# A change to a kernel

A Trainium2 kernel in raw Bass. Each change is traced through the code before it is run; then its result is given, and at the end why.

## The inputs

The reference program's inputs, by name, type and shape:

~~~text
L0_attn_x: float32 [8, 512, 256]
L0_attn_sf_w: float32 [256, 256]
L0_attn_sf_b: float32 [256]
L0_attn_mask: float32 [256, 256]
L0_attn_wq: float32 [256, 256]
L0_attn_bq: float32 [256]
L0_attn_wk: float32 [256, 256]
L0_attn_bk: float32 [256]
L0_attn_wv: float32 [256, 256]
L0_attn_bv: float32 [256]
L0_attn_wo: float32 [256, 256]
L0_attn_bo: float32 [256]
L0_attn_ff1_w: float32 [1024, 256]
L0_attn_ff1_b: float32 [1024]
L0_attn_ff2_w: float32 [256, 1024]
L0_attn_ff2_b: float32 [256]
L0_attn_g1: float32 [256]
L0_attn_b1: float32 [256]
L0_attn_g2: float32 [256]
L0_attn_b2: float32 [256]
L0_attn_g3: float32 [256]
L0_attn_b3: float32 [256]
L0_ffn_centroids: float32 [8, 256]
L0_ffn_ln_g: float32 [8, 256]
L0_ffn_ln_b: float32 [8, 256]
L0_ffn_w1: float32 [8, 1024, 256]
L0_ffn_b1: float32 [8, 1024]
L0_ffn_w2: float32 [8, 256, 1024]
L0_ffn_b2: float32 [8, 256]
~~~

## The kernel

This version passes the check below. Parts that the changes do not touch are left out, as marked.

~~~python
from contextlib import ExitStack
import concourse.bass as bass
from concourse import mybir
ALU = mybir.AluOpType
ACT = mybir.ActivationFunctionType
AX = mybir.AxisListType
F32 = mybir.dt.float32
BF16 = mybir.dt.bfloat16
I32 = mybir.dt.int32
U32 = mybir.dt.uint32
P = 128
NB, S, H = 8, 512, 256
NT = S // P
KD = H // P
NH, D = 16, 16
FF = 4 * H
FM = FF // P
NG = 4
NE = 8
N_TOK = NB * S
N_SLOT = (N_TOK + NE * (P - 1)) // P
XW = H + 4
EPS = 1e-5
UN = 3
assert N_SLOT % UN == 0
C_G1, C_B1, C_G2, C_B2, C_G3, C_B3, C_BQ, C_BK, C_F1B, C_ME, C_MO = 0, 2, 4, 6, 8, 10, 12, 14, 16, 24, 25
NCOL = 26
NCON = 2 * P + S + 2 * NT * NE + NT
NSLC = NE * 32 + NE * NE + N_SLOT * NE + N_SLOT
E_G, E_B, E_B1, E_B2 = 0, 2, 4, 12
EW = 12 + H
class Signal:
    def __init__(self, sem, per, step=1, ahead=0):
        self.sem, self.per, self.step, self.ahead = sem, per, step, ahead
    def inc(self, ins):
        return ins.then_inc(self.sem, self.step)
    def wait(self, eng, rnd, k=None):
        k = self.per if k is None else k
        value = rnd * (self.per * self.step) + (k + self.ahead) * self.step
        if isinstance(value, int) and value <= 0:
            return
        eng.wait_ge(self.sem, value)
class Chain:
    def __init__(self, eng, sem, per, ahead=0):
        self.eng, self.sem, self.per, self.k, self.ahead = eng, sem, per, 0, ahead
    def begin(self, rnd):
        self.rnd, self.k = rnd, self.ahead
    def link(self, ins):
        self.k += 1
        ins.then_inc(self.sem, 1)
        self.eng.wait_ge(self.sem, self.rnd * self.per + self.k)
    def end(self):
        assert self.k == self.per + self.ahead, (self.k, self.per)
def build(nc, x, sfw, sfm, wq, wk, wv, wo, ff1, ff2, cent, rows, cols, consts, slotc, w1, w2, epack, out):
    xs_dram = nc.dram_tensor("token_store", (N_TOK + P, XW), F32, kind="Internal").ap()
    table = nc.dram_tensor("slot_table", ((NE + 1) * N_TOK, 1), I32, kind="Internal").ap()
    ctx = ExitStack()
    with ctx:
        def sb(name, shape, dt=F32, stack=ctx):
            return stack.enter_context(nc.sbuf_tensor(name, shape, dt))
        def signal(name, per, step=1, ahead=0):
            return Signal(ctx.enter_context(nc.semaphore(name)), per, step, ahead)
        ps = ctx.enter_context(nc.psum_tensor("ps", [P, 8, 512], F32))
# ... lines 64 to 99 left out
def phase_1(nc, stack, signal, sb_, ps, g):
    def sb(name, shape, dt=F32):
        return sb_(name, shape, dt, stack)
    con, slc, nhalf, ident, tri_u, causal = g["con"], g["slc"], g["nhalf"], g["ident"], g["tri_u"], g["causal"]
    x, xs_dram, table = g["x"], g["xs_dram"], g["table"]
# ... lines 105 to 109 left out
    woT = sb("woT", [P, KD, H])
    ff1T = sb("ff1T", [P, KD, FF])
    ff2T = sb("ff2T", [P, FM, H])
    centT = sb("centT", [P, KD, NE])
    rowb = sb("rowb", [P, 4, H])
    col = sb("col", [P, NCOL])
    triu_b = sb("triu_b", [P, P], BF16)
    ones_b = sb("ones_b", [P, P], BF16)
    padid = sb("padid", [P, (NE + 1) * N_TOK // P], I32)
    zrow = sb("zrow", [P, XW])
    parts, at = {}, 0
    for name, size in (("xin", NT * H), ("xkf", NT * H), ("x1", NT * H), ("xh", NT * H), ("xT", KD * S), ("qT", KD * S),
                       ("kT", KD * 2 * S), ("vA", NT * NH * 32), ("att", 2 * 4 * S), ("num", S), ("ctxt", NT * H)):
        parts[name] = g["arena"][:, at:at + size]
        at += size
    assert at <= NE * FM * H
    def tiles(name):
        return parts[name].rearrange("p (t h) -> p t h", h=H)
    xin = tiles("xin")
    xkf = tiles("xkf")
    x1 = tiles("x1")
    xh = tiles("xh")
    ctxt = tiles("ctxt")
    xT = parts["xT"].rearrange("p (k s) -> p k s", k=KD)
    qT = parts["qT"].rearrange("p (k s) -> p k s", k=KD)
    kT = parts["kT"].rearrange("p (k g s) -> p k g s", k=KD, g=2)
    vA = parts["vA"].rearrange("p (t h c) -> p t h c", t=NT, h=NH)
    att = parts["att"].rearrange("p (b f s) -> p b f s", b=2, f=4)
    num = parts["num"]
    x2 = sb("x2", [P, NT, H])
    den = sb("den", [P, NT, 4])
    rden = sb("rden", [P, NT, 4])
    xh3 = sb("xh3", [P, NT, H])
    xT3 = sb("xT3", [P, KD, S])
    hT = sb("hT", [P, FM, S])
    ctxT = hT[:, 0:KD, :]
    sfM = hT[:, 0, :].rearrange("p (k h) -> p k h", k=KD)
    r2 = sb("r2", [P, NT, H])
    x4 = sb("x4", [P, NT, XW])
    x4T = xT3
# ... lines 150 to 160 left out
    cnt, til, end = sb("cnt", [1, NE]), sb("til", [1, NE]), sb("end", [1, NE])
    stats = {w: sb(f"st_{w}", [P, NT, 6]) for w in ("ln1", "ln2", "ln3", "ln4")}
    mv = {w: sb(f"mv_{w}", [P, NT, 2]) for w in stats}
    rstd = {w: sb(f"rs_{w}", [P, NT]) for w in stats}
    s_load, s_load_a, s_load_f = g["s_load"], g["s_load_a"], g["s_load_f"]
    spare, eps4 = g["spare"], g["eps4"]
    s_const = signal("s_const", 2)
    s_fill = signal("s_fill", 3)
    s_x = signal("s_x", 1, 16)
    s_pa = signal("s_pa", 1)
    s_pb = signal("s_pb", 1)
    s_var = {w: signal(f"s_var_{w}", 1) for w in stats}
    s_eps = {w: signal(f"s_eps_{w}", 1) for w in stats}
    s_rs = {w: signal(f"s_rs_{w}", 1) for w in stats}
    s_xh = {w: signal(f"s_xh_{w}", 1) for w in stats}
    s_T = {w: signal(f"s_T_{w}", 2) for w in stats}
    s_Te = {w: signal(f"s_Te_{w}", 1) for w in stats}
    s_Td = {w: signal(f"s_Td_{w}", 1) for w in stats}
    s_sf = signal("s_sf", 2)
    s_x1 = signal("s_x1", 2)
    s_xb2 = signal("s_xb2", 1)
    s_q = signal("s_q", 2)
    s_k = signal("s_k", 2)
    s_v = signal("s_v", 2)
    s_qe = signal("s_qe", 2)
    s_ke = signal("s_ke", 2)
    s_ve = signal("s_ve", 2)
    STEPS = NG * NT
    s_s = signal("s_s", STEPS)
    s_sa = signal("s_sa", STEPS)
    s_sm = signal("s_sm", STEPS)
    s_sd = signal("s_sd", STEPS)
    s_av = signal("s_av", STEPS)
    s_num = signal("s_num", NG)
    s_ct = signal("s_ct", NG)
    s_ctx = signal("s_ctx", NG)
    s_cT = signal("s_cT", 2)
    s_cTa = signal("s_cTa", 1)
    s_cTd = signal("s_cTd", 1)
    s_wo = signal("s_wo", 2)
    s_x2 = signal("s_x2", 2)
    s_r2 = signal("s_r2", 1)
    s_f1 = signal("s_f1", FM)
    s_f1e = signal("s_f1e", FM)
    s_f2 = signal("s_f2", 2)
    s_r3 = signal("s_r3", 2)
    s_af = signal("s_af", 1)
    s_afe = signal("s_afe", 1)
# ... lines 209 to 212 left out
    sem_cm = g["ctx"].enter_context(nc.semaphore("chain_main"))
    sem_cf = g["ctx"].enter_context(nc.semaphore("chain_ffn"))
    sem_cr = g["ctx"].enter_context(nc.semaphore("chain_route"))
    sem_ct = g["ctx"].enter_context(nc.semaphore("chain_table"))
    sem_cp = g["ctx"].enter_context(nc.semaphore("chain_pool"))
    LAST_FILL = 12
    PER_MAIN = 3 + 2 * NG
    PER_FFN = 6 + NT
    PER_RANK = 3
    def row(k):
        return rowb[:, k, :].unsqueeze(1).broadcast_to([P, NT, H])
    def statistics(who, eng, b, w, src, chain):
        if who == "dve":
            for t in range(NT):
                last = eng.bn_stats(stats[w][:, t, :], src[:, t, 0:H])
            chain.link(last)
            eng.tensor_copy(spare[:, 1:2], spare[:, 0:1])
            for t in range(NT):
                last = eng.bn_aggr(mv[w][:, t, :], stats[w][:, t, :])
            s_var[w].inc(last)
        elif who == "pool":
            s_var[w].wait(eng, b)
            s_eps[w].inc(eng.tensor_tensor(rstd[w][:, :], mv[w][:, :, 1], eps4[:, 0:NT], ALU.add))
            s_eps[w].wait(eng, b)
            s_rs[w].inc(eng.tensor_tensor(rstd[w][:, :], rstd[w][:, :], nhalf[:, 0:NT], ALU.pow))
    def normalise(who, eng, b, w, src, dst, ready):
        if who == "dve":
            ready(eng)
            s_rs[w].wait(eng, b)
            for t in range(NT):
                last = eng.tensor_scalar(dst[:, t, 0:H], src[:, t, 0:H], mv[w][:, t, 0:1], rstd[w][:, t:t + 1],
                                         ALU.subtract, ALU.mult)
            s_xh[w].inc(last)
    def transposes(who, eng, b, w, src, dst, banks, gc=None, bc=None, second="act", free=None):
        if who == "pe":
            s_xh[w].wait(eng, b)
            if free:
                free(eng)
            for kd in range(KD):
                for t in range(NT):
                    last = eng.transpose(ps[:, banks[kd], t * P:(t + 1) * P], src[:, t, kd * P:(kd + 1) * P], ident)
                s_T[w].inc(last)
            return
        for kd, owner, sig in ((0, "act", s_Te[w]), (1, second, s_Td[w])):
            if who != owner:
                continue
            s_T[w].wait(eng, b, kd + 1)
            o, i = dst[:, kd, :], ps[:, banks[kd], :]
            if owner == "act":
                if gc is None:
                    sig.inc(eng.activation(o, i, ACT.Copy))
                else:
                    sig.inc(eng.activation(o, i, ACT.Identity, bias=col[:, bc + kd:bc + kd + 1],
                                           scale=col[:, gc + kd:gc + kd + 1]))
            elif gc is None:
                sig.inc(eng.tensor_copy(o, i))
            else:
                sig.inc(eng.tensor_scalar(o, i, col[:, gc + kd:gc + kd + 1], col[:, bc + kd:bc + kd + 1],
                                          ALU.mult, ALU.add))
    def load_x(who, eng, b):
        if who == "sp":
            s_pa.wait(eng, b - 1)
            s_pb.wait(eng, b - 1)
            s_xh["ln1"].wait(eng, b - 1)
            s_x.inc(eng.dma_start(xin[:, :, :], x[bass.ds(b * S, S), :].rearrange("(t p) h -> p t h", p=P)))
    def load_w1(who, eng, b):
        if who == "sp":
            g["s_w1"].inc(eng.dma_start(g["w1_sb"][:, bass.ds(b * (KD * FF), KD * FF)],
                                        g["w1"][bass.ds(b * P, P), :]))
    def pre_a(who, eng, b):
        if who == "pool":
            s_x.wait(eng, b)
            s_xh["ln2"].wait(eng, b - 1)
            s_pa.inc(eng.tensor_tensor(x1[:, :, :], xin[:, :, :], row(0), ALU.add))
    def pre_b(who, eng, b):
        if who == "pool":
            s_r2.wait(eng, b - 1)
            s_pb.inc(eng.tensor_tensor(xkf[:, :, :], xin[:, :, :], row(2), ALU.add))
    def ln1(who, eng, b, chain):
        if who == "dve":
            s_x.wait(eng, b)
        statistics(who, eng, b, "ln1", xin, chain)
        normalise(who, eng, b, "ln1", xin, xh, lambda e: s_T["ln2"].wait(e, b - 1))
    def ln1_T(who, eng, b):
        def free(e):
            s_sa.wait(e, b - 1)
        if who == "act":
            s_v.wait(eng, b - 1)
        transposes(who, eng, b, "ln1", xh, xT, (0, 1), C_G1, C_B1, "act", free)
    def sf(who, eng, b):
        if who == "pe":
            s_Te["ln1"].wait(eng, b)
            s_Td["ln1"].wait(eng, b)
            s_sd.wait(eng, b - 1)
            for t in range(NT):
                for kd in range(KD):
                    last = eng.matmul(ps[:, 2 + t // 2, (t % 2) * H:(t % 2) * H + H], xT[:, kd, t * P:(t + 1) * P],
                                      sfT[:, kd, :], start=kd == 0, stop=kd == KD - 1)
                if t % 2:
                    s_sf.inc(last)
        elif who == "dve":
            s_pa.wait(eng, b)
            for i in range(2):
                s_sf.wait(eng, b, i + 1)
                v = x1[:, 2 * i:2 * i + 2, :]
                s_x1.inc(eng.tensor_tensor(v, ps[:, 2 + i, :].rearrange("p (t h) -> p t h", t=2), v, ALU.add))
            s_x1.wait(eng, b)
    def pre2(who, eng, b):
        if who == "pool":
            s_x1.wait(eng, b)
            s_xh["ln3"].wait(eng, b - 1)
            s_r2.wait(eng, b - 1)
            s_xb2.inc(eng.tensor_tensor(x2[:, :, :], x1[:, :, :], row(1), ALU.add))
    def ln2(who, eng, b, chain):
        statistics(who, eng, b, "ln2", x1, chain)
        normalise(who, eng, b, "ln2", x1, xh, lambda e: s_T["ln1"].wait(e, b))
    def ln2_T(who, eng, b):
        def free(e):
            s_cTa.wait(e, b - 1)
            s_cTd.wait(e, b - 1)
        if who in ("act", "dve"):
            s_sf.wait(eng, b)
        transposes(who, eng, b, "ln2", xh, xT, (0, 1), C_G2, C_B2, "dve", free)
    def queries_keys(who, eng, b):
        if who == "pe":
            if isinstance(b, int) and b == 0:
                s_load_a.wait(eng, 0)
            s_Te["ln2"].wait(eng, b)
            s_Td["ln2"].wait(eng, b)
            for w, b0, sig in ((wqT, 2, s_q), (wkT, 4, s_k)):
                if b0 == 2:
                    s_x1.wait(eng, b)
                else:
                    s_x2.wait(eng, b - 1)
                for m in range(KD):
                    for kd in range(KD):
                        last = eng.matmul(ps[:, b0 + m, :], w[:, kd, m * P:(m + 1) * P], xT[:, kd, :],
                                          start=kd == 0, stop=kd == KD - 1)
                    sig.inc(last)
        elif who == "act":
            s_s.wait(eng, b - 1)
            for m in range(KD):
                s_q.wait(eng, b, m + 1)
                s_qe.inc(eng.activation(qT[:, m, :], ps[:, 2 + m, :], ACT.Identity, bias=col[:, C_BQ + m:C_BQ + m + 1]))
        elif who == "dve":
            s_s.wait(eng, b - 1)
            for m in range(KD):
                s_k.wait(eng, b, m + 1)
                for par, mask in ((0, C_ME), (1, C_MO)):
                    last = eng.tensor_scalar(kT[:, m, par, :], ps[:, 4 + m, :], col[:, C_BK + m:C_BK + m + 1],
                                             col[:, mask:mask + 1], ALU.add, ALU.mult)
                s_ke.inc(last)
    def values(who, eng, b):
        if who == "pe":
            for t in range(NT):
                if t == 2:
                    s_pos.wait(eng, b - 2)
                for kd in range(KD):
                    last = eng.matmul(ps[:, t // 2, (t % 2) * H:(t % 2) * H + H], xT[:, kd, t * P:(t + 1) * P],
                                      wvT[:, kd, :], start=kd == 0, stop=kd == KD - 1)
                if t % 2:
                    s_v.inc(last)
        elif who == "dve":
            s_av.wait(eng, b - 1)
            for i in range(2):
                s_v.wait(eng, b, i + 1)
                for j in range(2):
                    last = eng.tensor_tensor(vA[:, 2 * i + j, :, 0:D],
                                             ps[:, i, j * H:(j + 1) * H].rearrange("p (h d) -> p h d", h=NH),
                                             rowb[:, 3, :].rearrange("p (h d) -> p h d", h=NH), ALU.add)
                s_ve.inc(last)
    def scores(who, eng, b, n):
        gt, gp, kt = n // 8, (n // 4) % 2, n % 4
        q0, w = kt * P, S - kt * P
        buf = n % 2
        if who == "pe":
            if n == 0:
                s_qe.wait(eng, b)
                s_ke.wait(eng, b)
                s_ve.wait(eng, b)
            else:
                s_sa.wait(eng, b, n)
                s_sd.wait(eng, b, n)
            for s in range(4):
                r = slice(32 * s, 32 * s + 32)
                last = eng.matmul(ps[:, s, q0:S], kT[r, gt, gp, q0:q0 + P], qT[r, gt, q0:S], start=True, stop=True)
            s_s.inc(last)
        elif who == "act":
            s_s.wait(eng, b, n + 1)
            s_av.wait(eng, b, n - 1)
            s_sa.inc(eng.activation(att[:, buf, 0:2, q0:S], ps[:, 0:2, q0:S], ACT.Relu))
        elif who == "pool":
            s_sa.wait(eng, b, n + 1)
            v = att[:, buf, 0:2, q0:q0 + P]
            s_sm.inc(eng.tensor_tensor(v, v, causal[:, 0:P].unsqueeze(1).broadcast_to([P, 2, P]), ALU.mult))
        elif who == "dve":
            s_s.wait(eng, b, n + 1)
            s_av.wait(eng, b, n - 1)
            for s in (2, 3):
                last = eng.scalar_tensor_tensor(out=att[:, buf, s, q0:S], in0=ps[:, s, q0:S], scalar=0.0,
                                                in1=causal[:, 0:w], op0=ALU.max, op1=ALU.mult)
            s_sd.inc(last)
    def weigh(who, eng, b, n):
        if who != "pe":
            return
        gt, gp, kt = n // 8, (n // 4) % 2, n % 4
        q0, buf = kt * P, n % 2
        s_sm.wait(eng, b, n + 1)
        s_sd.wait(eng, b, n + 1)
        if n == 0:
            s_ke.wait(eng, b)
        elif kt == 0:
            s_num.wait(eng, b, n // 4)
        for s in range(4):
            head = 8 * gt + 2 * s + gp
            last = eng.matmul(ps[32 * s:32 * s + 32, 4, q0:S], vA[:, kt, head, :], att[:, buf, s, q0:S],
                              start=kt == 0, stop=kt == NT - 1)
        s_av.inc(last)
    def group_out(who, eng, b, grp, chain):
        gt, gp = grp // 2, grp % 2
        if who == "act":
            s_av.wait(eng, b, 4 * grp + 4)
            if grp == 0:
                s_ct.wait(eng, b - 1)
            else:
                s_ct.wait(eng, b, grp)
            s_num.inc(eng.activation(num[:, :], ps[:, 4, :], ACT.Copy))
        elif who == "pe":
            s_num.wait(eng, b, grp + 1)
            if grp:
                s_ctx.wait(eng, b, grp)
            for t in range(NT):
                last = eng.transpose(ps[:, 5, t * P:(t + 1) * P], num[:, t * P:(t + 1) * P], ident)
            s_ct.inc(last)
        elif who == "dve":
            s_ct.wait(eng, b, grp + 1)
            v = ps[:, 5, :].rearrange("p (t s c) -> p t s c", t=NT, s=4)
            chain.link(eng.tensor_scalar(den[:, :, :], v[:, :, :, D], 1e-9, None, ALU.add))
            chain.link(eng.reciprocal(rden[:, :, :], den[:, :, :]))
            if grp == 0:
                s_cT.wait(eng, b - 1)
            o = ctxt[:, :, :].rearrange("p t (g s q d) -> p g q t s d", g=2, s=4, q=2)
            for t in range(NT):
                last = eng.tensor_tensor(o[:, gt, gp, t], v[:, t, :, 0:D],
                                         rden[:, t, :].unsqueeze(2).broadcast_to([P, 4, D]), ALU.mult)
            s_ctx.inc(last)
    def ctx_T(who, eng, b, ffn, next_x):
        if who == "pe":
            s_ctx.wait(eng, b)
            if next_x:
                s_Te["ln1"].wait(eng, b + 1)
                s_Td["ln1"].wait(eng, b + 1)
            else:
                s_sa.wait(eng, b)
            for kd in range(KD):
                for t in range(NT):
                    last = eng.transpose(ps[:, kd, t * P:(t + 1) * P], ctxt[:, t, kd * P:(kd + 1) * P], ident)
                s_cT.inc(last)
        elif who in ("act", "dve"):
            kd = 0 if who == "act" else 1
            s_cT.wait(eng, b, kd + 1)
            if ffn:
                s_f2.wait(eng, b - 1)
            else:
                s_const.wait(eng, 0)
            if who == "act":
                s_cTa.inc(eng.activation(ctxT[:, 0, :], ps[:, 0, :], ACT.Copy))
            else:
                s_cTd.inc(eng.tensor_copy(ctxT[:, 1, :], ps[:, 1, :]))
    def proj_o(who, eng, b):
        if who == "pe":
            s_cTa.wait(eng, b)
            s_cTd.wait(eng, b)
            for t in range(NT):
                for kd in range(KD):
                    last = eng.matmul(ps[:, 4 + t // 2, (t % 2) * H:(t % 2) * H + H], ctxT[:, kd, t * P:(t + 1) * P],
                                      woT[:, kd, :], start=kd == 0, stop=kd == KD - 1)
                if t % 2:
                    s_wo.inc(last)
        elif who == "dve":
            s_xb2.wait(eng, b)
            for i in range(2):
                s_wo.wait(eng, b, i + 1)
                v = x2[:, 2 * i:2 * i + 2, :]
                s_x2.inc(eng.tensor_tensor(v, ps[:, 4 + i, :].rearrange("p (t h) -> p t h", t=2), v, ALU.add))
            s_x2.wait(eng, b)
    def residual2(who, eng, b):
        if who == "pool":
            s_x2.wait(eng, b)
            s_xh["ln4"].wait(eng, b - 1)
            s_r2.inc(eng.tensor_tensor(r2[:, :, :], xkf[:, :, :], x2[:, :, :], ALU.add))
    def ln3(who, eng, b, chain, between):
        statistics(who, eng, b, "ln3", x2, chain)
        between()
        normalise(who, eng, b, "ln3", x2, xh3, lambda e: s_T["ln3"].wait(e, b - 1))
    def ln3_T(who, eng, b):
        def free(e):
            s_afe.wait(e, b - 1)
            s_Td["ln4"].wait(e, b - 1)
        if who in ("act", "dve"):
            s_af.wait(eng, b - 1)
        transposes(who, eng, b, "ln3", xh3, xT3, (6, 7), C_G3, C_B3, "act", free)
    def ffn1(who, eng, b, m):
        if who == "pe":
            if m == 0:
                s_Te["ln3"].wait(eng, b)
                s_Td["ln3"].wait(eng, b)
            if m >= 2:
                s_f1e.wait(eng, b, m - 1)
# ... lines 522 to 524 left out
            s_f1.inc(last)
        elif who == "act":
            s_f1.wait(eng, b, m + 1)
            if m == 0:
                s_f2.wait(eng, b - 1)
                s_wo.wait(eng, b)
            s_f1e.inc(eng.activation(hT[:, m, :], ps[:, 6 + m % 2, :], ACT.Relu,
                                     bias=col[:, C_F1B + m:C_F1B + m + 1]))
    def ffn2(who, eng, b, t, half):
        if who == "pe":
            if t == 0 and half == 0:
                s_f1e.wait(eng, b)
            for m in range(4 * half, 4 * half + 4):
                last = eng.matmul(ps[:, 6 + t // 2, (t % 2) * H:(t % 2) * H + H], hT[:, m, t * P:(t + 1) * P],
                                  ff2T[:, m, :], start=m == 0, stop=m == FM - 1)
            if t % 2 and half:
                s_f2.inc(last)
        elif who == "dve" and t % 2 and half:
            i = t // 2
            s_f2.wait(eng, b, i + 1)
            s_r2.wait(eng, b)
            v = r2[:, 2 * i:2 * i + 2, :]
            s_r3.inc(eng.tensor_tensor(v, ps[:, 6 + i, :].rearrange("p (t h) -> p t h", t=2), v, ALU.add))
            if i:
                s_r3.wait(eng, b)
    def ln4(who, eng, b, chain):
        statistics(who, eng, b, "ln4", r2, chain)
        normalise(who, eng, b, "ln4", r2, x4, lambda e: (s_xstore.wait(e, b - 1), s_T["ln4"].wait(e, b - 1)))
    def ln4_T(who, eng, b):
        def free(e):
            s_r3.wait(e, b)
        transposes(who, eng, b, "ln4", x4, x4T, (6, 7), None, None, "dve", free)
    def affinity(who, eng, b, chain):
        if who == "pe":
            s_Te["ln4"].wait(eng, b)
            s_Td["ln4"].wait(eng, b)
            for t in range(NT):
                for kd in range(KD):
                    last = eng.matmul(ps[:, 6, t * NE:(t + 1) * NE], x4T[:, kd, t * P:(t + 1) * P], centT[:, kd, :],
                                      start=kd == 0, stop=kd == KD - 1)
            s_af.inc(last)
        elif who == "dve":
            s_af.wait(eng, b)
            s_rk.wait(eng, b - 1)
            d8 = g["desc8"].rearrange("p (t e) -> p t e", t=NT)
            s_afe.inc(eng.tensor_copy(aff[:, :, :], ps[:, 6, 0:NT * NE].rearrange("p (t e) -> p t e", t=NT)))
            s_afe.wait(eng, b)
            chain.link(eng.tensor_reduce(x4[:, :, H], aff[:, :, :], AX.X, ALU.max))
            chain.link(eng.tensor_tensor(ohf[:, :, :], aff[:, :, :],
                                         x4[:, :, H].unsqueeze(2).broadcast_to([P, NT, NE]), ALU.is_equal))
            chain.link(eng.tensor_tensor(ohf[:, :, :], ohf[:, :, :], d8, ALU.mult))
            chain.link(eng.tensor_reduce(amax2[:, :], ohf[:, :, :], AX.X, ALU.max))
            chain.link(eng.tensor_copy(cum[:, 0, :], cum[:, NT, :]))
            s_oh.inc(eng.tensor_tensor(oh[:, :, :], ohf[:, :, :],
                                       amax2[:, :].unsqueeze(2).broadcast_to([P, NT, NE]), ALU.is_equal))
            s_oh.wait(eng, b)
            for t in range(NT):
                chain.link(eng.tensor_tensor(cum[:, t + 1, :], cum[:, t, :], oh[:, t, :], ALU.add))
        elif who == "sp":
            s_oh.wait(eng, b)
            s_xstore.inc(eng.dma_start(xs_dram[bass.ds(b * S, S), :].rearrange("(t p) c -> p t c", p=P), x4[:, :, :]))
    def rank(who, eng, b, chain):
        if who == "pe":
            eng.wait_ge(sem_cf, b * PER_FFN + PER_FFN)
# ... lines 589 to 605 left out
    def scatter_ids(who, eng, b):
        if who == "pool":
            for t in range(NT):
                s_scat[t].wait(eng, b - 1)
            s_pos.wait(eng, b)
            eng.tensor_tensor(spare[:, 3:4], spare[:, 2:3], spare[:, 2:3], ALU.add)
            for t in range(NT):
                s_scat[t].inc(eng.indirect_dma_start(
                    out=table, out_offset=bass.IndirectOffsetOnAxis(ap=posi[:, t:t + 1], axis=0),
                    in_=toki[:, t:t + 1], in_offset=None))
    def iteration(who, eng, i, main, ffn, rk, chains, next_x):
        cm, cf, cr = chains.get("m"), chains.get("f"), chains.get("r")
# ... lines 618 to 623 left out
        dve_only, not_dve = ("dve", None) if who == "dve" else (None, who)
        units = []
        if ffn:
            units = [lambda m=m: ffn1(who, eng, f, m) for m in range(FM)]
            units += [lambda t=t, h=h: ffn2(who, eng, f, t, h) for t in range(NT) for h in range(2)]
        def fill(count):
            for unit in units[:count]:
                unit()
            del units[:count]
        if main:
            if next_x:
                load_x(who, eng, i + 1)
            load_w1(who, eng, i)
            pre2(who, eng, i)
            queries_keys(who, eng, i)
        if rk:
            rank(who, eng, i - 2, cr)
            scatter_ids(who, eng, i - 2)
        if ffn:
            ln3_T(who, eng, f)
        if main:
            values(who, eng, i)
            fill(2)
            for n in range(STEPS + 1):
                if n < STEPS:
                    scores(who, eng, i, n)
                if n:
                    weigh(who, eng, i, n - 1)
                if n and n % 4 == 0:
                    group_out(act_only, eng, i, n // 4 - 1, cm)
                if n % 4 == 1 and n > 1 and n < STEPS:
                    group_out(others, eng, i, n // 4 - 1, cm)
                if n == 8 and next_x:
                    ln1(who, eng, i + 1, cm)
                    pre_a(who, eng, i + 1)
                if ffn and n == LAST_FILL + 1:
                    assert not units
                    ln4(who, eng, f, cf)
                fill(1 if n else 2)
            if ffn:
                ln4_T(who, eng, f)
            if next_x:
                ln1_T(who, eng, i + 1)
            group_out(others, eng, i, NG - 1, cm)
            if next_x:
                sf(who, eng, i + 1)
            ctx_T(who, eng, i, ffn, next_x)
            if ffn:
                affinity(not_dve, eng, f, cf)
            proj_o(not_dve, eng, i)
            if next_x:
                ln2(who, eng, i + 1, cm)
                ln2_T(who, eng, i + 1)
            proj_o(dve_only, eng, i)
            ln3(who, eng, i, cm, lambda: ffn and affinity(dve_only, eng, f, cf))
            residual2(who, eng, i)
            if next_x:
                pre_b(who, eng, i + 1)
        else:
            fill(len(units))
            ln4(who, eng, f, cf)
            ln4_T(who, eng, f)
            affinity(who, eng, f, cf)
            if who == "dve":
                cr.end()
                cr.begin(f)
            rank(who, eng, f, cr)
            scatter_ids(who, eng, f)
        if who == "dve":
            if main:
                if not next_x:
                    cm.k += 2
                cm.end()
            if ffn:
                cf.end()
            if rk:
                cr.end()
    def run(who, eng):
        chains = {}
        if who == "dve":
            chains = {"m": Chain(eng, sem_cm, PER_MAIN), "f": Chain(eng, sem_cf, PER_FFN),
                      "r": Chain(eng, sem_cr, PER_RANK)}
            chains["m"].begin(0)
        cm = chains.get("m")
        ln1(who, eng, 0, cm)
        pre_a(who, eng, 0)
        pre_b(who, eng, 0)
        ln1_T(who, eng, 0)
        sf(who, eng, 0)
        ln2(who, eng, 0, cm)
        ln2_T(who, eng, 0)
        if who == "dve":
            cm.ahead = cm.k
        iteration(who, eng, 0, True, False, False, chains, True)
        if who == "pe":
            s_load_f.wait(eng, 0)
# ... lines 720 to 726 left out
    def load_w2(eng):
        s_wo.wait(eng, NB - 1)
        s_num.wait(eng, NB - 1)
        s_x2.wait(eng, NB - 1)
        s_r2.wait(eng, NB - 1)
        for e in range(NE):
            g["s_w2"].inc(eng.dma_start(g["arena"][:, e * FM * H:(e + 1) * FM * H], g["w2"][e * P:(e + 1) * P, :]))
    with nc.Block() as block:
        @block.sync
        def _(eng):
            load_x("sp", eng, 0)
            for sig, d, src in ((s_load, con[:, :], g["consts"]), (s_load, col[:, :], g["cols"]),
                                (s_load, sfT[:, :, :], g["sfw"]), (s_load, sfM[:, :, :], g["sfm"]),
                                (s_load, rowb[:, :, :], g["rows"]),
# ... lines 741 to 772 left out
        def _(eng):
            s_load.wait(eng, 0)
            run("act", eng)
        @block.tensor
        def _(eng):
            s_load.wait(eng, 0)
            s_const.wait(eng, 0)
            s_fill.wait(eng, 0)
            run("pe", eng)
            s_cnt.inc(eng.matmul(ps[0:1, 0, 0:NE], ones_b[:, 0:1], cum[:, NT, :], start=True, stop=True))
        @block.vector
        def _(eng):
            eng.memset(spare[:, 0:2], 0.0)
            s_load.wait(eng, 0)
            s_fill.wait(eng, 0)
            eng.tensor_copy(triu_b[:, :], tri_u)
            s_pos.inc(eng.tensor_copy(tokf[:, :], g["tok0"]))
            s_const.inc(eng.tensor_tensor(sfT[:, :, :], sfT[:, :, :], sfM[:, :, :], ALU.mult))
            s_const.inc(eng.tensor_copy(ohf[:, :, :], g["desc8"].rearrange("p (t e) -> p t e", t=NT)))
            s_const.wait(eng, 0)
            run("dve", eng)
            s_load_f.wait(eng, 0)
            s_cnt.wait(eng, 0)
            ch = Chain(eng, sem_ct, 0)
# ... lines 797 to 806 left out
            t8 = tmp[:, 0:NE * 32].rearrange("p (e k) -> p e k", e=NE)
            ch.link(eng.tensor_tensor(t8, cnt[:, :].unsqueeze(2).broadcast_to([1, NE, 32]), k128, ALU.is_gt))
            ch.link(eng.tensor_reduce(til[:, :], t8, AX.X, ALU.add))
            t8 = tmp[:, 0:NE * NE].rearrange("p (e f) -> p e f", e=NE)
            ch.link(eng.tensor_tensor(t8, til[:, :].unsqueeze(1).broadcast_to([1, NE, NE]), le, ALU.mult))
            ch.link(eng.tensor_reduce(end[:, :], t8, AX.X, ALU.add))
            ind = tmp[:, 0:N_SLOT * NE].rearrange("p (j e) -> p j e", e=NE)
            eb = end[:, :].unsqueeze(1).broadcast_to([1, N_SLOT, NE])
            tabf = g["tabf"]
            ch.link(eng.tensor_tensor(ind, eb, jj, ALU.is_le))
# ... lines 817 to 828 left out
def phase_2(nc, stack, signal, sb_, ps, g):
    def sb(name, shape, dt=F32):
        return sb_(name, shape, dt, stack)
# ... lines 832 to 835 left out
    R = range(UN)
# ... lines 837 to 862 left out
    def wait(eng, n, m, u, ago=0):
        sg[n].wait(eng, m, u + 1 - ago)
    def wait_d(eng, d, m, u, ago=0):
        k = u - ago
        d[k % UN].wait(eng, m + k // UN)
    def at(m, u, ahead):
        k = u + ahead
        return m + k // UN, k % UN
    def fetch_ids(who, eng, m, u):
        if who == "sp":
            j = m * UN + u
            wait(eng, "ids2", m, u, UN)
            wait_d(eng, d_xg, m, u, UN)
            row = eng.value_load(tab[0:1, bass.ds(j + N_SLOT, 1)], min_val=0, max_val=NE * N_TOK)
            d_ids[u].inc(eng.dma_start(ids[u][:, :], table[bass.ds(row, P), :]))
    def fetch_ep(who, eng, m, u):
        if who == "sp":
            j = m * UN + u
            wait(eng, "y", m, u, UN)
            wait(eng, "hTa", m, u, UN)
            row = eng.value_load(tab[0:1, bass.ds(j + 2 * N_SLOT, 1)], min_val=0, max_val=(NE - 1) * P)
            d_ep[u].inc(eng.dma_start(ep[u][:, :], epack[bass.ds(row, P), :]))
    def gather(who, eng, m, u):
        if who == "pool":
            wait_d(eng, d_ids, m, u)
            wait(eng, "xh", m, u, UN)
            wait(eng, "xx", m, u, UN)
            eng.tensor_tensor(carry[:, u:u + 1], spare[:, 2:3], spare[:, 2:3], ALU.add)
            d_xg[u].inc(eng.indirect_dma_start(out=xg[u][:, :], out_offset=None, in_=xs_dram,
                                               in_offset=bass.IndirectOffsetOnAxis(ap=ids[u][:, :], axis=0)))
    def stats(who, eng, m, u, k, src, dst, done, ready):
        if who == "dve":
            sg[f"st{k}"].inc(eng.bn_stats(st[k][u][:, :], src))
# ... lines 896 to 906 left out
    def norm(who, eng, m, u):
        if who in ("dve", "act"):
            wait_d(eng, d_xg, m, u)
        stats(who, eng, m, u, 0, xg[u][:, 0:H], xh[u][:, :], "xh", lambda e: wait(e, "xT", m, u, UN))
        if who == "act":
            wait(eng, "al", m, u, UN)
# ... lines 913 to 920 left out
    def keep_ids(who, eng, m, u):
        if who == "pool":
            wait_d(eng, d_out, m, u, UN)
            sg["ids2"].inc(eng.tensor_tensor(ids2[u][:, :], ids[u][:, :], zero[:, :], ALU.add))
# ... lines 925 to 968 left out
        elif who in ("act", "dve"):
# ... lines 970 to 993 left out
    def finish(who, eng, m, u):
        if who == "dve":
            wait(eng, "xx", m, u)
            wait(eng, "al", m, u)
            wait(eng, "y", m, u)
            sg["r"].inc(eng.scalar_tensor_tensor(out=rr[u][:, :], in0=rr[u][:, :], scalar=al[u][:, :], in1=xx[u][:, :],
                                                 op0=ALU.mult, op1=ALU.add))
            wait(eng, "r", m, u)
        stats(who, eng, m, u, 1, rr[u][:, :], oo[u][:, :], "o", lambda e: wait_d(e, d_out, m, u, UN))
    def scatter(who, eng, m, u):
        if who == "pool":
            wait(eng, "o", m, u)
            eng.tensor_tensor(spare[:, 3:4], spare[:, 2:3], spare[:, 2:3], ALU.add)
            d_out[u].inc(eng.indirect_dma_start(out=out, out_offset=bass.IndirectOffsetOnAxis(ap=ids2[u][:, :], axis=0),
                                                in_=oo[u][:, :], in_offset=None, bounds_check=N_TOK - 1,
                                                oob_is_err=False))
    def slot(who, eng, m, u, first=False, last=False):
# ... lines 1011 to 1033 left out
    def run(who, eng):
        M = N_SLOT // UN
# ... lines 1036 to 1060 left out
        def _(eng):
            run("sp", eng)
        @block.gpsimd
        def _(eng):
            s_zero.inc(eng.memset(zero[:, :], 0))
            s_zero.wait(eng, 0)
            run("pool", eng)
        @block.scalar
        def _(eng):
            run("act", eng)
        @block.tensor
        def _(eng):
            g["s_w1"].wait(eng, 0)
            g["s_w2"].wait(eng, 0)
            run("pe", eng)
        @block.vector
        def _(eng):
            run("dve", eng)
def kernel(**inputs):
# ... lines 1080 to 1083 left out
    def by_rows(w):
        return np.ascontiguousarray(w.T.reshape(-1, P, w.shape[0]).transpose(1, 0, 2))
    def column(v):
        return v.reshape(-1, P).T
    f32 = np.float32
    c = "L0_attn_"
    half = (np.arange(P) // D % 2)[:, None]
    scale = f32(D ** -0.5)
# ... lines 1092 to 1096 left out
    consts = np.concatenate([
        np.eye(P), i[:, None] < i[None, :], i[:, None] <= np.arange(S)[None, :],
        np.broadcast_to(np.tile(NE - e, NT), (P, NT * NE)), np.broadcast_to(np.tile(e * N_TOK, NT), (P, NT * NE)),
        i[:, None] + P * np.arange(NT)[None, :]], axis=1).astype(f32)
    slotc = np.concatenate([np.tile(P * np.arange(32), NE), np.tril(np.ones((NE, NE))).ravel(),
# ... lines 1102 to 1114 left out
    for name, v in arrays.items():
        v = np.ascontiguousarray(v)
        feed[f"in_{name}"] = v
        args.append(nc.dram_tensor(f"in_{name}", v.shape, mybir.dt.from_np(v.dtype), kind="ExternalInput").ap())
    out = nc.dram_tensor("out_y", (N_TOK, H), F32, kind="ExternalOutput").ap()
# ... lines 1120 to 1123 left out
~~~

## The check

Each version is built for the chip and then run in the instruction-level simulator with its race detector on. The run must end, and the outputs must be finite and agree with the reference within bounds. A version can fail by a data race, a semaphore race, a deadlock, NaN or inf, wrong values, a read of memory that it has not written, or a refusal by the build. The simulator fills memory that was never written with NaN and refuses most reads of bytes that still belong to an earlier tile.

## Change 1, to the kernel above

~~~diff
--- before.py
+++ after.py
@@ -113,6 +113,7 @@
     centT = sb("centT", [P, KD, NE])
     rowb = sb("rowb", [P, 4, H])
     col = sb("col", [P, NCOL])
+    bkm = sb("bkm", [P, 2])
     triu_b = sb("triu_b", [P, P], BF16)
     ones_b = sb("ones_b", [P, P], BF16)
     padid = sb("padid", [P, (NE + 1) * N_TOK // P], I32)
@@ -164,7 +165,7 @@
     rstd = {w: sb(f"rs_{w}", [P, NT]) for w in stats}
     s_load, s_load_a, s_load_f = g["s_load"], g["s_load_a"], g["s_load_f"]
     spare, eps4 = g["spare"], g["eps4"]
-    s_const = signal("s_const", 2)
+    s_const = signal("s_const", 3)
     s_fill = signal("s_fill", 3)
     s_x = signal("s_x", 1, 16)
     s_pa = signal("s_pa", 1)
@@ -183,10 +184,11 @@
     s_k = signal("s_k", 2)
     s_v = signal("s_v", 2)
     s_qe = signal("s_qe", 2)
-    s_ke = signal("s_ke", 2)
+    s_ke = signal("s_ke", 1)
+    s_ka = signal("s_ka", 1)
     s_ve = signal("s_ve", 2)
     STEPS = NG * NT
-    s_s = signal("s_s", STEPS)
+    s_s = signal("s_s", 2 * STEPS)
     s_sa = signal("s_sa", STEPS)
     s_sm = signal("s_sm", STEPS)
     s_sd = signal("s_sd", STEPS)
@@ -195,8 +197,7 @@
     s_ct = signal("s_ct", NG)
     s_ctx = signal("s_ctx", NG)
     s_cT = signal("s_cT", 2)
-    s_cTa = signal("s_cTa", 1)
-    s_cTd = signal("s_cTd", 1)
+    s_cTa = signal("s_cTa", 2)
     s_wo = signal("s_wo", 2)
     s_x2 = signal("s_x2", 2)
     s_r2 = signal("s_r2", 1)
@@ -219,12 +220,23 @@
     PER_MAIN = 3 + 2 * NG
     PER_FFN = 6 + NT
     PER_RANK = 3
+    last_stats = {}
     def row(k):
         return rowb[:, k, :].unsqueeze(1).broadcast_to([P, NT, H])
-    def statistics(who, eng, b, w, src, chain):
+    def row_stats(eng, w, src, half):
+        for t in (2 * half, 2 * half + 1):
+            last = eng.bn_stats(stats[w][:, t, :], src[:, t, 0:H])
+        return last
+    def add_product(who, eng, b, w, ready, bank, dst, done, chain):
+        for i in range(2):
+            ready.wait(eng, b, i + 1)
+            v = dst[:, 2 * i:2 * i + 2, :]
+            done.inc(eng.tensor_tensor(v, ps[:, bank + i, :].rearrange("p (t h) -> p t h", t=2), v, ALU.add))
+            done.wait(eng, b, i + 1)
+            last = row_stats(eng, w, dst, i)
+        return last
+    def statistics(who, eng, b, w, last, chain):
         if who == "dve":
-            for t in range(NT):
-                last = eng.bn_stats(stats[w][:, t, :], src[:, t, 0:H])
             chain.link(last)
             eng.tensor_copy(spare[:, 1:2], spare[:, 0:1])
             for t in range(NT):
@@ -289,9 +301,12 @@
             s_r2.wait(eng, b - 1)
             s_pb.inc(eng.tensor_tensor(xkf[:, :, :], xin[:, :, :], row(2), ALU.add))
     def ln1(who, eng, b, chain):
+        last = None
         if who == "dve":
             s_x.wait(eng, b)
-        statistics(who, eng, b, "ln1", xin, chain)
+            row_stats(eng, "ln1", xin, 0)
+            last = row_stats(eng, "ln1", xin, 1)
+        statistics(who, eng, b, "ln1", last, chain)
         normalise(who, eng, b, "ln1", xin, xh, lambda e: s_T["ln2"].wait(e, b - 1))
     def ln1_T(who, eng, b):
         def free(e):
@@ -299,7 +314,7 @@
         if who == "act":
             s_v.wait(eng, b - 1)
         transposes(who, eng, b, "ln1", xh, xT, (0, 1), C_G1, C_B1, "act", free)
-    def sf(who, eng, b):
+    def sf(who, eng, b, chain):
         if who == "pe":
             s_Te["ln1"].wait(eng, b)
             s_Td["ln1"].wait(eng, b)
@@ -312,24 +327,19 @@
                     s_sf.inc(last)
         elif who == "dve":
             s_pa.wait(eng, b)
-            for i in range(2):
-                s_sf.wait(eng, b, i + 1)
-                v = x1[:, 2 * i:2 * i + 2, :]
-                s_x1.inc(eng.tensor_tensor(v, ps[:, 2 + i, :].rearrange("p (t h) -> p t h", t=2), v, ALU.add))
-            s_x1.wait(eng, b)
+            return add_product(who, eng, b, "ln2", s_sf, 2, x1, s_x1, chain)
     def pre2(who, eng, b):
         if who == "pool":
             s_x1.wait(eng, b)
             s_xh["ln3"].wait(eng, b - 1)
             s_r2.wait(eng, b - 1)
             s_xb2.inc(eng.tensor_tensor(x2[:, :, :], x1[:, :, :], row(1), ALU.add))
-    def ln2(who, eng, b, chain):
-        statistics(who, eng, b, "ln2", x1, chain)
+    def ln2(who, eng, b, last, chain):
+        statistics(who, eng, b, "ln2", last, chain)
         normalise(who, eng, b, "ln2", x1, xh, lambda e: s_T["ln1"].wait(e, b))
     def ln2_T(who, eng, b):
         def free(e):
             s_cTa.wait(e, b - 1)
-            s_cTd.wait(e, b - 1)
         if who in ("act", "dve"):
             s_sf.wait(eng, b)
         transposes(who, eng, b, "ln2", xh, xT, (0, 1), C_G2, C_B2, "dve", free)
@@ -354,14 +364,18 @@
             for m in range(KD):
                 s_q.wait(eng, b, m + 1)
                 s_qe.inc(eng.activation(qT[:, m, :], ps[:, 2 + m, :], ACT.Identity, bias=col[:, C_BQ + m:C_BQ + m + 1]))
+            s_k.wait(eng, b, 1)
+            for par, mask in ((0, C_ME), (1, C_MO)):
+                last = eng.activation(kT[:, 0, par, :], ps[:, 4, :], ACT.Identity, bias=bkm[:, par:par + 1],
+                                      scale=col[:, mask:mask + 1])
+            s_ka.inc(last)
         elif who == "dve":
             s_s.wait(eng, b - 1)
-            for m in range(KD):
-                s_k.wait(eng, b, m + 1)
-                for par, mask in ((0, C_ME), (1, C_MO)):
-                    last = eng.tensor_scalar(kT[:, m, par, :], ps[:, 4 + m, :], col[:, C_BK + m:C_BK + m + 1],
-                                             col[:, mask:mask + 1], ALU.add, ALU.mult)
-                s_ke.inc(last)
+            s_k.wait(eng, b, 2)
+            for par, mask in ((0, C_ME), (1, C_MO)):
+                last = eng.tensor_scalar(kT[:, 1, par, :], ps[:, 5, :], col[:, C_BK + 1:C_BK + 2],
+                                         col[:, mask:mask + 1], ALU.add, ALU.mult)
+            s_ke.inc(last)
     def values(who, eng, b):
         if who == "pe":
             for t in range(NT):
@@ -388,17 +402,20 @@
         if who == "pe":
             if n == 0:
                 s_qe.wait(eng, b)
+                s_ka.wait(eng, b)
                 s_ke.wait(eng, b)
                 s_ve.wait(eng, b)
-            else:
-                s_sa.wait(eng, b, n)
-                s_sd.wait(eng, b, n)
             for s in range(4):
+                if n and s == 0:
+                    s_sa.wait(eng, b, n)
+                elif n and s == 2:
+                    s_sd.wait(eng, b, n)
                 r = slice(32 * s, 32 * s + 32)
                 last = eng.matmul(ps[:, s, q0:S], kT[r, gt, gp, q0:q0 + P], qT[r, gt, q0:S], start=True, stop=True)
-            s_s.inc(last)
+                if s % 2:
+                    s_s.inc(last)
         elif who == "act":
-            s_s.wait(eng, b, n + 1)
+            s_s.wait(eng, b, 2 * n + 1)
             s_av.wait(eng, b, n - 1)
             s_sa.inc(eng.activation(att[:, buf, 0:2, q0:S], ps[:, 0:2, q0:S], ACT.Relu))
         elif who == "pool":
@@ -406,7 +423,7 @@
             v = att[:, buf, 0:2, q0:q0 + P]
             s_sm.inc(eng.tensor_tensor(v, v, causal[:, 0:P].unsqueeze(1).broadcast_to([P, 2, P]), ALU.mult))
         elif who == "dve":
-            s_s.wait(eng, b, n + 1)
+            s_s.wait(eng, b, 2 * n + 2)
             s_av.wait(eng, b, n - 1)
             for s in (2, 3):
                 last = eng.scalar_tensor_tensor(out=att[:, buf, s, q0:S], in0=ps[:, s, q0:S], scalar=0.0,
@@ -417,13 +434,15 @@
             return
         gt, gp, kt = n // 8, (n // 4) % 2, n % 4
         q0, buf = kt * P, n % 2
-        s_sm.wait(eng, b, n + 1)
-        s_sd.wait(eng, b, n + 1)
         if n == 0:
-            s_ke.wait(eng, b)
+            s_ka.wait(eng, b)
         elif kt == 0:
             s_num.wait(eng, b, n // 4)
         for s in range(4):
+            if s == 0:
+                s_sm.wait(eng, b, n + 1)
+            elif s == 2:
+                s_sd.wait(eng, b, n + 1)
             head = 8 * gt + 2 * s + gp
             last = eng.matmul(ps[32 * s:32 * s + 32, 4, q0:S], vA[:, kt, head, :], att[:, buf, s, q0:S],
                               start=kt == 0, stop=kt == NT - 1)
@@ -468,41 +487,35 @@
                 for t in range(NT):
                     last = eng.transpose(ps[:, kd, t * P:(t + 1) * P], ctxt[:, t, kd * P:(kd + 1) * P], ident)
                 s_cT.inc(last)
-        elif who in ("act", "dve"):
-            kd = 0 if who == "act" else 1
-            s_cT.wait(eng, b, kd + 1)
+        elif who == "act":
             if ffn:
                 s_f2.wait(eng, b - 1)
             else:
                 s_const.wait(eng, 0)
-            if who == "act":
-                s_cTa.inc(eng.activation(ctxT[:, 0, :], ps[:, 0, :], ACT.Copy))
-            else:
-                s_cTd.inc(eng.tensor_copy(ctxT[:, 1, :], ps[:, 1, :]))
-    def proj_o(who, eng, b):
-        if who == "pe":
-            s_cTa.wait(eng, b)
-            s_cTd.wait(eng, b)
-            for t in range(NT):
+            for kd in range(KD):
+                s_cT.wait(eng, b, kd + 1)
+                s_cTa.inc(eng.activation(ctxT[:, kd, :], ps[:, kd, :], ACT.Copy))
+    def proj_o(who, eng, b, tiles):
+        if who == "pe":
+            if tiles[0] == 0:
+                s_cTa.wait(eng, b)
+            for t in tiles:
                 for kd in range(KD):
                     last = eng.matmul(ps[:, 4 + t // 2, (t % 2) * H:(t % 2) * H + H], ctxT[:, kd, t * P:(t + 1) * P],
                                       woT[:, kd, :], start=kd == 0, stop=kd == KD - 1)
                 if t % 2:
                     s_wo.inc(last)
-        elif who == "dve":
+    def add_o(who, eng, b, chain):
+        if who == "dve":
             s_xb2.wait(eng, b)
-            for i in range(2):
-                s_wo.wait(eng, b, i + 1)
-                v = x2[:, 2 * i:2 * i + 2, :]
-                s_x2.inc(eng.tensor_tensor(v, ps[:, 4 + i, :].rearrange("p (t h) -> p t h", t=2), v, ALU.add))
-            s_x2.wait(eng, b)
+            return add_product(who, eng, b, "ln3", s_wo, 4, x2, s_x2, chain)
     def residual2(who, eng, b):
         if who == "pool":
             s_x2.wait(eng, b)
             s_xh["ln4"].wait(eng, b - 1)
             s_r2.inc(eng.tensor_tensor(r2[:, :, :], xkf[:, :, :], x2[:, :, :], ALU.add))
-    def ln3(who, eng, b, chain, between):
-        statistics(who, eng, b, "ln3", x2, chain)
+    def ln3(who, eng, b, last, chain, between):
+        statistics(who, eng, b, "ln3", last, chain)
         between()
         normalise(who, eng, b, "ln3", x2, xh3, lambda e: s_T["ln3"].wait(e, b - 1))
     def ln3_T(who, eng, b):
@@ -545,10 +558,9 @@
             s_r2.wait(eng, b)
             v = r2[:, 2 * i:2 * i + 2, :]
             s_r3.inc(eng.tensor_tensor(v, ps[:, 6 + i, :].rearrange("p (t h) -> p t h", t=2), v, ALU.add))
-            if i:
-                s_r3.wait(eng, b)
-    def ln4(who, eng, b, chain):
-        statistics(who, eng, b, "ln4", r2, chain)
+            s_r3.wait(eng, b, i + 1)
+            last_stats["ln4"] = row_stats(eng, "ln4", r2, i)
+    def ln4(who, eng, b):
         normalise(who, eng, b, "ln4", r2, x4, lambda e: (s_xstore.wait(e, b - 1), s_T["ln4"].wait(e, b - 1)))
     def ln4_T(who, eng, b):
         def free(e):
@@ -656,32 +668,36 @@
                 if n == 8 and next_x:
                     ln1(who, eng, i + 1, cm)
                     pre_a(who, eng, i + 1)
-                if ffn and n == LAST_FILL + 1:
+                fill(1 if n else 2)
+                if ffn and n == LAST_FILL:
                     assert not units
-                    ln4(who, eng, f, cf)
-                fill(1 if n else 2)
+                    statistics(who, eng, f, "ln4", last_stats.get("ln4"), cf)
+            if ffn:
+                ln4(who, eng, f)
+            if next_x:
+                ln1_T(who, eng, i + 1)
             if ffn:
                 ln4_T(who, eng, f)
-            if next_x:
-                ln1_T(who, eng, i + 1)
             group_out(others, eng, i, NG - 1, cm)
             if next_x:
-                sf(who, eng, i + 1)
+                last = sf(who, eng, i + 1, cm)
             ctx_T(who, eng, i, ffn, next_x)
             if ffn:
                 affinity(not_dve, eng, f, cf)
-            proj_o(not_dve, eng, i)
+            proj_o(who, eng, i, (0, 1, 2))
             if next_x:
-                ln2(who, eng, i + 1, cm)
+                ln2(who, eng, i + 1, last, cm)
                 ln2_T(who, eng, i + 1)
-            proj_o(dve_only, eng, i)
-            ln3(who, eng, i, cm, lambda: ffn and affinity(dve_only, eng, f, cf))
+            proj_o(who, eng, i, (3,))
+            last = add_o(who, eng, i, cm)
+            ln3(who, eng, i, last, cm, lambda: ffn and affinity(dve_only, eng, f, cf))
             residual2(who, eng, i)
             if next_x:
                 pre_b(who, eng, i + 1)
         else:
             fill(len(units))
-            ln4(who, eng, f, cf)
+            statistics(who, eng, f, "ln4", last_stats.get("ln4"), cf)
+            ln4(who, eng, f)
             ln4_T(who, eng, f)
             affinity(who, eng, f, cf)
             if who == "dve":
@@ -709,8 +725,8 @@
         pre_a(who, eng, 0)
         pre_b(who, eng, 0)
         ln1_T(who, eng, 0)
-        sf(who, eng, 0)
-        ln2(who, eng, 0, cm)
+        last = sf(who, eng, 0, cm)
+        ln2(who, eng, 0, last, cm)
         ln2_T(who, eng, 0)
         if who == "dve":
             cm.ahead = cm.k
@@ -787,6 +803,8 @@
             s_fill.wait(eng, 0)
             eng.tensor_copy(triu_b[:, :], tri_u)
             s_pos.inc(eng.tensor_copy(tokf[:, :], g["tok0"]))
+            s_const.inc(eng.tensor_tensor(bkm[:, :], col[:, C_ME:C_ME + 2], col[:, C_BK:C_BK + 1].broadcast_to([P, 2]),
+                                          ALU.mult))
             s_const.inc(eng.tensor_tensor(sfT[:, :, :], sfT[:, :, :], sfM[:, :, :], ALU.mult))
             s_const.inc(eng.tensor_copy(ohf[:, :, :], g["desc8"].rearrange("p (t e) -> p t e", t=NT)))
             s_const.wait(eng, 0)
~~~

### Trace

1. Hunks in order.
- New tile `bkm` [P, 2] fp32; `s_const` per 2→3.
- `s_ke` per 1, new `s_ka` per 1, `s_s` per 32, `s_cTa` per 2, `s_cTd` removed.
- `row_stats`, `add_product`: bn_stats per half, behind `done.wait(eng, b, i + 1)`; `statistics` takes `last`.
- `ln1`, `sf`, `ln2`, `ln2_T` adapted.
- `queries_keys`: ACT writes `kT[:, 0]` from bank 4, reading `bkm`; DVE keeps `kT[:, 1]`, bank 5.
- `scores`: waits split at s=0 and s=2, two `s_s` increments per step.
- `weigh`: `s_ka` replaces `s_ke`; `s_sm` and `s_sd` split.
- `ctx_T`: ACT copies banks 0 and 1.
- `proj_o` takes tiles; `add_o` is new; `ffn2` runs ln4 stats.
- `iteration`: ln4 statistics at n=12, `ln4` after the loop, `ln1_T` before `ln4_T`, `proj_o` split (0,1,2)/(3,).
- DVE prologue writes `bkm`.

2. `bkm`: is the write ordered before the first read? The writer is DVE: `s_const.inc(eng.tensor_tensor(bkm[:, :], ...))`. The reader is ACT: `bias=bkm[:, par:par + 1]`. The ACT block has only `s_load.wait(eng, 0)`, so the order must come through another engine. PE starts with `s_const.wait(eng, 0)`, value 0+3·1=3, met only by all three DVE increments. ACT reads after `s_k.wait(eng, 0, 1)`, incremented by a PE matmul issued behind that wait. Ordered. The values: mask·x + mask·bk equals (x+bk)·mask, and `C_MO = C_ME + 1` matches the columns of `bkm`. Operands are fp32 SBUF on 128 partitions; pointer bias and scale on ACT are legal. The growth is 8 bytes and one net semaphore count of zero.

3. Counts. `s_s`: 16 steps × 2 = 32. `s_ke`, `s_ka`: one each per batch. `s_cTa`: KD=2. `s_wo`: t=1 and t=3 give 2. The chain links are unchanged: ln1, ln2, ln3 and 2·4 give 11; ln4 plus 5+NT give 10. Units: 8+8=16; fill(2), n=0 takes 2, n=1..12 take 12, total 16, so `assert not units` holds after the fill at n=12. `rank` waits on `sem_cf` for the full count, and ln4's link still precedes affinity's.

4. `kT[:, 0]` overwrite by ACT: the readers are the previous batch's score matmuls; ACT's `s_s.wait(eng, b - 1)` is (b−1)·32+32, all of them. The PE reader waits `s_ka`. Bank 4: PE writes it after `s_x2.wait(eng, b - 1)`; ACT reads after `s_k` 1 while PE writes bank 5. `weigh` n=0 rewrites bank 4 after `s_ka`. Bank 5 is next written by `group_out` transposes, behind the `s_ke` wait in `scores` n=0 on the same PE stream. Both banks are covered.

5. `scores`. n=0: ACT waits `s_s` 1 (s=0,1 done; banks 0,1), DVE waits 2. n=7: ACT 15, DVE 16. n=15: 31, 32. An increment on s=1 covers s=0, since the Trainium skill, "TensorE: Matmul & The Clock Gate", states that matmuls complete in program order. At step n, banks 0,1 are rewritten after `s_sa` n, banks 2,3 after `s_sd` n: each reader of step n−1 is done. ACT reads banks 0,1 while PE writes 2,3: different banks. At n=0, banks 0,1 are freed by `s_ve`, banks 2,3 by `s_qe`. `att[:, buf]` is rewritten after `s_av` n−1, as before.

6. `weigh`. s=0,1 read `att` planes 0,1 after `s_sm` n+1; s=2,3 read planes 2,3 after `s_sd` n+1. Each plane is read behind its last writer.

7. `add_product`. `sf`, b=0: wait `s_sf` 1, add on `x1[:, 0:2]`, wait `s_x1` 1, bn_stats on tiles 0,1; then `s_sf` 2, bank 3, `s_x1` 2. The same-engine read after write has its semaphore. Between these bn_stats and `chain.link(last)` in `ln2`, DVE has no other instruction: `ctx_T` has no DVE branch now, `affinity(not_dve...)` passes None, `proj_o` is PE only. `bn_aggr` waits on the last bn_stats; the tile 0,1 stats lie before the second add, whose `s_x1` was awaited. For ln4, `ffn2` t=1 half 1 is unit 11 (fill at n=8), t=3 half 1 is unit 15 (n=12), followed at once by `statistics`. `last_stats` is set by the DVE trace before its use. An increment is attached to `last` only when linked; it carries no other. `mv["ln4"]` is rewritten after the previous `normalise`, many awaited DVE links earlier.

8. `ctx_T`. ACT writes `ctxT[:, 1]` = `hT[:, 1]` after `s_f2.wait(b - 1)`, or `s_const` 3 for b=0, which covers the `sfM` read. The removed `s_cTd` waits guarded bank 1 and `ctxT[:, 1]`; `s_cTa.wait(e, b - 1)` at full count 2 takes over in `ln2_T`, and `s_cTa.wait(eng, b)` in `proj_o`. DVE's dropped `s_f2` wait is repeated in `ffn2`. ACT reads bank 0 while PE writes bank 1.

9. Split `proj_o`. Bank 5 holds t=2 (columns 0:256) and t=3 (256:512). Between them PE issues the `ln2_T` transposes to banks 0,1 only. t=2 is a closed group (start kd=0, stop kd=1) before t=3 starts; per the Trainium skill, "PSUM — Partial Sum Buffer", the first matmul clears bits and leaves data, so t=2's result survives. Is bank 5 free at t=2? DVE's last `group_out` reads end at `s_ctx`, awaited by PE in `ctx_T`. Bank 4: ACT's `num` copy is awaited in `group_out` PE. DVE reads bank 4 after `s_wo` 1 and bank 5 after `s_wo` 2, which follows t=3. The next bank 4/5 write waits `s_x2` b−1.

10. Deadlock by the split? PE's t=3 waits behind `s_xh["ln2"]` (i+1). DVE's order is `ln2`, `ln2_T`, `add_o`; `ln2` needs `s_sf`, Pool's `s_rs` and `s_T["ln1"]`, none behind t=3. ACT's `ffn1` m=0 wait on `s_wo` b comes one iteration later. Pool order: ln1 stats (n=8), ln4 stats (n=12), ln2, ln3, matching DVE's `s_var` order. No cycle forms.

11. Reordered tail. `ln1_T` PE waits `s_xh["ln1"]` i+1 and `s_sa` i (banks 0,1 free); ACT waits `s_v` i. DVE `ln4` waits `s_xstore`, `s_T["ln4"]` f−1 and `s_rs`, all earlier. `ln4_T` PE waits `s_xh["ln4"]` and `s_r3`. On ACT the order is `num` copy (n=16), ln1 copies, ln4 copy, ctx copies; PE's order is ln1, ln4, `group_out`, `sf`, `ctx_T`, consistent. On DVE: `ln4`, `ln4_T` copy (needs PE's ln4 transposes, which precede the `group_out` transposes), `group_out`. `x4T` = `xT3` is rewritten after `s_T["ln4"]`, behind all `ffn1` matmuls on PE. `r2` bn_stats reads precede `s_xh["ln4"]`, awaited by `residual2`.

12. Last trips. With `next_x` false, `last` is set by `add_o` before `ln3`; `cm.k += 2` still covers ln1 and ln2. The final branch fills all units, then runs `statistics`. Lines of `iteration`, `run`, `rank`, `build` are left out and are not guessed at.

13. Weighing. No step reached a fault. The riskiest new access is ACT's read of `bkm`, which has no direct wait; PE's `s_const.wait(eng, 0)` followed by `s_k.wait(eng, b, 1)` closes it. Next is the split of bank 5, closed by `s_wo` being incremented at t=3. The forecast is a pass.

Verdict before the run: it passes the check (chance of passing: 80 in 100).

### Result

The version passed the check.

## Why change 1 passed

A near version failed with a data race:

~~~text
PsumBankConflict: PSUM bank conflict (core 0): Activation READ(ps) and the earlier DVE READ(ps) both use PSUM bank 4, partitions 0-31, and nothing orders them: the earlier instruction is DVE instruction #36 and engine Activation is only synchronized with DVE instructions through #35.
[cut]
~~~

From that version to this one:

~~~diff
--- before.py
+++ after.py
@@ -114,5 +114,5 @@
     rowb = sb("rowb", [P, 4, H])
     col = sb("col", [P, NCOL])
-    bkm = sb("bkm", [P, KD])
+    bkm = sb("bkm", [P, 2])
     triu_b = sb("triu_b", [P, P], BF16)
     ones_b = sb("ones_b", [P, P], BF16)
@@ -185,6 +185,6 @@
     s_v = signal("s_v", 2)
     s_qe = signal("s_qe", 2)
-    s_ke = signal("s_ke", 2)
-    s_ka = signal("s_ka", 2)
+    s_ke = signal("s_ke", 1)
+    s_ka = signal("s_ka", 1)
     s_ve = signal("s_ve", 2)
     STEPS = NG * NT
@@ -365,14 +365,16 @@
                 s_q.wait(eng, b, m + 1)
                 s_qe.inc(eng.activation(qT[:, m, :], ps[:, 2 + m, :], ACT.Identity, bias=col[:, C_BQ + m:C_BQ + m + 1]))
-            for m in range(KD):
-                s_k.wait(eng, b, m + 1)
-                s_ka.inc(eng.activation(kT[:, m, 0, :], ps[:, 4 + m, :], ACT.Identity, bias=bkm[:, m:m + 1],
-                                        scale=col[:, C_ME:C_ME + 1]))
+            s_k.wait(eng, b, 1)
+            for par, mask in ((0, C_ME), (1, C_MO)):
+                last = eng.activation(kT[:, 0, par, :], ps[:, 4, :], ACT.Identity, bias=bkm[:, par:par + 1],
+                                      scale=col[:, mask:mask + 1])
+            s_ka.inc(last)
         elif who == "dve":
             s_s.wait(eng, b - 1)
-            for m in range(KD):
-                s_k.wait(eng, b, m + 1)
-                s_ke.inc(eng.tensor_scalar(kT[:, m, 1, :], ps[:, 4 + m, :], col[:, C_BK + m:C_BK + m + 1],
-                                           col[:, C_MO:C_MO + 1], ALU.add, ALU.mult))
+            s_k.wait(eng, b, 2)
+            for par, mask in ((0, C_ME), (1, C_MO)):
+                last = eng.tensor_scalar(kT[:, 1, par, :], ps[:, 5, :], col[:, C_BK + 1:C_BK + 2],
+                                         col[:, mask:mask + 1], ALU.add, ALU.mult)
+            s_ke.inc(last)
     def values(who, eng, b):
         if who == "pe":
@@ -435,5 +437,4 @@
         if n == 0:
             s_ka.wait(eng, b)
-            s_ke.wait(eng, b)
         elif kt == 0:
             s_num.wait(eng, b, n // 4)
@@ -803,5 +804,5 @@
             eng.tensor_copy(triu_b[:, :], tri_u)
             s_pos.inc(eng.tensor_copy(tokf[:, :], g["tok0"]))
-            s_const.inc(eng.tensor_tensor(bkm[:, :], col[:, C_BK:C_BK + KD], col[:, C_ME:C_ME + 1].broadcast_to([P, KD]),
+            s_const.inc(eng.tensor_tensor(bkm[:, :], col[:, C_ME:C_ME + 2], col[:, C_BK:C_BK + 1].broadcast_to([P, 2]),
                                           ALU.mult))
             s_const.inc(eng.tensor_tensor(sfT[:, :, :], sfT[:, :, :], sfM[:, :, :], ALU.mult))
~~~

The change splits the evacuation of the key projection between ScalarE and VectorE, and that split is where it could most easily have broken. The Trainium skill, "PSUM — Partial Sum Buffer", states the deciding rule: two different engines on one bank and 32-partition quadrant at once collide, a read against a read included.

This version gives each engine a whole bank. ScalarE reads only `ps[:, 4, :]` after `s_k.wait(eng, b, 1)`, for both parities. VectorE reads only `ps[:, 5, :]` after `s_k.wait(eng, b, 2)`.

The near version split by parity instead. Both engines read `ps[:, 4 + m, :]` behind the same `s_k.wait(eng, b, m + 1)`, and neither waits for the other. The message reports an Activation read and a DVE read of bank 4 with nothing between them. The pair is likely these two reads at m = 0, since the message names the bank and not the lines. Message and skill page agree. In the original kernel VectorE alone read both banks of the key projection.

With the keys in bank 4 read by ScalarE only, `s_ka.wait(eng, b)` in `weigh` is enough before TensorE rewrites it. Bank 5 is covered by `s_ke.wait(eng, b)` in `scores`. `bkm` now holds `C_BK` times each mask, indexed by `par`. Behaviour on a chip is not run.

The trace in hindsight. Step 4 decided it: it gave bank 4 to ScalarE and bank 5 to VectorE and closed both rewrites with `s_ka` and `s_ke`. It tested reader against writer only and never named the read-against-read collision that the near version hit. The ranking in step 13 put `bkm` first, while the near run points at the bank split. Step 3's chain counts, and the round `f` in steps 7 to 11, rest on left-out lines of `iteration`, `run` and `rank`. The pass settles, for the simulator, the indirect order on `bkm` and the split of `proj_o` over bank 5.

To carry over. When the evacuation of a PSUM result is divided between ScalarE and VectorE, list the banks and quadrants each engine reads: two reads of one bank and quadrant need an order between them, so divide by bank or by quadrant, or order the two reads. Then check that the next TensorE write to each bank waits on that bank's new reader.
